# A change to a kernel

A Trainium2 kernel in raw Bass. Each change is traced through the code before it is run; then its result is given, and at the end why.

## The inputs

From the reference program:

~~~python
kernel_name = 'mk_adj_preln_d2_adj_r2_4a706d'
_drawn_inputs = setup_inputs
def setup_inputs(seed: int=0):
    np.random.seed(seed)
    _w = jnp.asarray
    def _rec_inputs():
        import jax
        import jax.numpy as jnp
        _gk = jax.random.key(seed)
        x = -0.0002928 + 1 * jax.random.normal(jax.random.fold_in(_gk, 1), (32, 256, 256), jnp.float32)
        _a = jax.random.bernoulli(jax.random.fold_in(_gk, 2), 0.015625, (32, 256, 256))
        _a = jnp.logical_or(_a, jnp.swapaxes(_a, -1, -2))
        _a = jnp.logical_or(_a, jnp.eye(256, dtype=bool))
        adj = _a.astype(jnp.int32)
        return (x, adj)
    x, adj = _rec_inputs()
    def _L0_gnn_setup():
        import jax, jax.numpy as jnp
        import numpy as np
        ALPHA = 0.2
        def _leaky(x):
            return jnp.where(x >= 0, x, ALPHA * x)
        key = jax.random.key(seed)
        k1, k2, k3, k4 = jax.random.split(key, 4)
        B, N, F_in, F_out = (4, 1024, 256, 256)
        h = jax.random.normal(k1, (B, N, F_in), dtype=jnp.float32)
        W = jax.random.normal(k2, (F_in, F_out), dtype=jnp.float32) * 0.05
        a = jax.random.normal(k3, (2 * F_out, 1), dtype=jnp.float32) * 0.05
        adj = jax.random.randint(k4, (B, N, N), 0, 2, dtype=jnp.int32)
        return {'h': h, 'W': W, 'a': a, 'adj': adj}
    _L0_gnn_all = _L0_gnn_setup()
    _L0_gnn_in = {k: v for k, v in _L0_gnn_all.items() if k in ('W', 'a')}
    del _L0_gnn_all
    def _L1_gnn_setup():
        import jax, jax.numpy as jnp
        import numpy as np
        B, N, H, NH = (8, 512, 256, 8)
        DK = H // NH
        key = jax.random.key(seed)
        ks = jax.random.split(key, 6)
        x = jax.random.normal(ks[0], (B, N, H), dtype=jnp.float32)
        adj = jax.random.randint(ks[1], (B, N, N), 0, 2, dtype=jnp.int32)
        adj = jnp.maximum(adj, jnp.eye(N, dtype=jnp.int32)[None])
        s = 1.0 / np.sqrt(H)
        Wq = jax.random.normal(ks[2], (H, H), dtype=jnp.float32) * s
        Wk = jax.random.normal(ks[3], (H, H), dtype=jnp.float32) * s
        Wv = jax.random.normal(ks[4], (H, H), dtype=jnp.float32) * s
        Wg = jax.random.normal(ks[5], (H, 2 * H), dtype=jnp.float32) * (1.0 / np.sqrt(2 * H))
        bg = jnp.zeros((H,), dtype=jnp.float32)
        return {'x': x, 'adj': adj, 'Wq': Wq, 'Wk': Wk, 'Wv': Wv, 'Wg': Wg, 'bg': bg}
    _L1_gnn_all = _L1_gnn_setup()
    _L1_gnn_in = {k: v for k, v in _L1_gnn_all.items() if k in ('Wq', 'Wk', 'Wv', 'Wg', 'bg')}
    del _L1_gnn_all
    return {'x': x, 'adj': adj, 'L0_gnn_W': _L0_gnn_in['W'], 'L0_gnn_a': _L0_gnn_in['a'], 'L1_gnn_Wq': _L1_gnn_in['Wq'], 'L1_gnn_Wk': _L1_gnn_in['Wk'], 'L1_gnn_Wv': _L1_gnn_in['Wv'], 'L1_gnn_Wg': _L1_gnn_in['Wg'], 'L1_gnn_bg': _L1_gnn_in['bg']}
def setup_inputs(seed=0):
    import zlib
    import numpy as np
    out = dict(_drawn_inputs(seed))
    spreads = {'L1_gnn_bg': (0.0, 0.539)}
    factors = {}
    for name, (base, spread) in spreads.items():
        noise = np.random.default_rng([zlib.crc32(name.encode()), seed]).standard_normal(out[name].shape)
        drawn = base * np.exp(spread * noise) if base else spread * noise
        out[name] = jnp.asarray(drawn.astype(out[name].dtype))
    for name, factor in factors.items():
        out[name] = (out[name] * factor).astype(out[name].dtype)
    return out
~~~

## The kernel

This version passes the check below. Parts that the changes do not touch are left out, as marked.

~~~python
import concourse.bass as bass
from concourse import mybir
from contextlib import ExitStack
def gnn_kernel(nc: bass.Bass, x, adj, w0, a0, wq, wk, wv, wg, bg, out):
    f32, f32r, bf16, i32 = mybir.dt.float32, mybir.dt.float32r, mybir.dt.bfloat16, mybir.dt.int32
    ALU = mybir.AluOpType
    ACT = mybir.ActivationFunctionType
    B, N, F = x.shape
    P = 128
    NH = 8
    DK = F // NH
    PAIRS = B // 2
    T = 2 * N // P
    NT = 2 * N
    FT = F // P
    HG = P // DK
    UN = 2 * NH
    NEG = -1e30
    BIG = 3e38
    SLOPE = 0.2
    EPS = 1e-5
    EMAX = 1e18
# ... lines 23 to 29 stand in the diff
    ctx = ExitStack()
    with ctx:
        def sb(name, shape, dt):
            return ctx.enter_context(nc.sbuf_tensor(name, shape, dt))
# ... lines 34 to 37 left out
        ident = sb("ident", [P, P], f32)
        identb = sb("identb", [P, P], bf16)
        ones = sb("ones", [P, DK], f32)
        w0h, w0l = sb("w0h", [P, FT, F + 2], f32r), sb("w0l", [P, FT, F + 2], f32r)
        wqh, wql = sb("wqh", [P, FT, F], f32r), sb("wql", [P, FT, F], f32r)
        wkh, wkl = sb("wkh", [P, FT, F], f32r), sb("wkl", [P, FT, F], f32r)
        wvh, wvl = sb("wvh", [P, FT, F], f32r), sb("wvl", [P, FT, F], f32r)
        wgh, wgl = sb("wgh", [P, 2 * FT, F], f32r), sb("wgl", [P, 2 * FT, F], f32r)
        nbg = sb("nbg", [P, FT], f32)
        eps = sb("eps", [P, 1], f32)
        tiny = sb("tiny", [1, 64], f32)
        X = sb("X", [P, T, F], f32)
        ADJ = sb("ADJ", [P, T, N], i32)
        CL = sb("CL", [P, T, N], bf16)
        M0 = sb("M0", [P, T, N], bf16)
        M1 = [sb(f"M1_{k}", [P, T, N], bf16) for k in range(2)]
        MN = [sb(f"MN_{k}", [P, T, N], bf16) for k in range(2)]
        XN = sb("XN", [P, T, F], f32)
# ... lines 56 to 61 stand in the diff
        PRQl = sb("PRQl", [P, FT, NT], f32)
        QS = [sb(f"QS_{k}", [P, NH, NT], f32r) for k in range(2)]
        KS = [sb(f"KS_{k}", [P, NH, NT], f32r) for k in range(2)]
        V = [sb(f"V_{k}", [P, T, F], f32) for k in range(2)]
        bst = sb("bst", [P, T, 6], f32)
# ... lines 67 to 70 left out
        ngm = sb("ngm", [P, T], f32)
        rs0 = sb("rs0", [P, T], f32)
        ri0 = sb("ri0", [P, T], f32)
        NM = sb("NM", [P, T, NH], f32)
# ... lines 75 to 77 left out
        C = sb("C", [P, FT, NT], f32)
        Ch, Cl = sb("Ch", [P, FT, NT], f32r), sb("Cl", [P, FT, NT], f32r)
        D = sb("D", [P, FT, NT], f32)
        G = sb("G", [P, FT, NT], f32)
        PR = [[WH[:, :, :].rearrange("p t f -> p (t f)")[:, 0:FT * NT].rearrange("p (f n) -> p f n", f=FT), PRQl[:, :, :]],
# ... lines 83 to 85 left out
        G0, G1, S0, S1, T0, T1, BC, BR = [bank(n) for n in ("G0", "G1", "S0", "S1", "T0", "T1", "BC", "BR")]
        SB, TB = [S0, S1], [T0, T1]
        c_made, w_in, a_in, wa_made, w_tr, w_hi, w_lo, ks_ones, bg_neg = [
            sem(n) for n in ("c_made", "w_in", "a_in", "wa_made", "w_tr", "w_hi", "w_lo", "ks_ones", "bg_neg")]
        x_in, adj_in, out_done = sem("x_in"), sem("adj_in"), sem("out_done")
        stacked = sems("stacked", 2)
        max_in = sems("max_in", 2)
        ln_bst, ln_mv, ln_log, ln_rstd, ln_xn = [sems(n, 2) for n in ("ln_bst", "ln_mv", "ln_log", "ln_rstd", "ln_xn")]
        h_t, h_hi, h_lo = sems("h_t", 4), sems("h_hi", 4), sems("h_lo", 4)
        xn_sub = sem("xn_sub")
        adj_cut, mn_made, adj_t, clt_made, m0_made, m1_made = [
            sem(n) for n in ("adj_cut", "mn_made", "adj_t", "clt_made", "m0_made", "m1_made")]
        wh_mm, wh_out, sib_t, e0_max, e0_nm, e0_ngm, e0_add, e0_leaky, e0_exp, e0_rinv, wh_norm = [
            sem(n) for n in ("wh_mm", "wh_out", "sib_t", "e0_max", "e0_nm", "e0_ngm", "e0_add", "e0_leaky", "e0_exp", "e0_rinv", "wh_norm")]
        hp_mm, hp_relu, hp_x, x1_made = [sem(n) for n in ("hp_mm", "hp_relu", "hp_x", "x1_made")]
        qk_mm, qk_hi, qk_lo = sem("qk_mm"), sem("qk_hi"), sem("qk_lo")
        v_mm, v_out = sem("v_mm"), sem("v_out")
        s_mm, s_max = sems("s_mm", 4), sems("s_max", 4)
        m_t, m_hi, m_lo = sem("m_t"), sem("m_hi"), sem("m_lo")
        st_mm, p_exp = sems("st_mm", 4), sems("p_exp", 4)
        pv_mm = sem("pv_mm")
        r_log, r_inv, c_made_, c_hi, c_lo, d_sub, d_made = [
            sem(n) for n in ("r_log", "r_inv", "c_out", "c_hi", "c_lo", "d_sub", "d_made")]
        z_mm, z_exp = sem("z_mm"), sem("z_exp")
        g_cut, g_log, g_made, gd_made, r_made = [sem(n) for n in ("g_cut", "g_log", "g_made", "gd_made", "r_made")]
        r_t, fin = sem("r_t"), sem("fin")
        def count(pair, k=1, per=1):
# ... lines 113 to 117 left out
        def after(eng, s, pair, k=1, per=1):
            value = count(pair, k, per)
            if value is not None:
                eng.wait_ge(s, value)
        slot = [0]
# ... lines 123 to 141 left out
        def prev(pair, n=1):
            return pair[0], pair[1] - n
# ... lines 144 to 148 left out
        def _(sp):
# ... lines 150 to 152 left out
            sp.dma_start(WH[:, 0:2, 0:F], w0.rearrange("(f p) o -> p f o", p=P)).then_inc(a_in, 16)
            sp.dma_start(E0[:, 2:4, :], a0.rearrange("(j o) u -> u j o", j=2).broadcast_to([P, 2, F])).then_inc(a_in, 16)
            for name, w in (("wq", wq), ("wk", wk), ("wv", wv)):
                sp.dma_start(stage[name], w.rearrange("(f p) c -> p f c", p=P)).then_inc(w_in, 16)
            sp.dma_start(G[:, :, :], wg.rearrange("(f p) c -> p f c", p=P)).then_inc(w_in, 16)
            with nc.allow_non_contiguous_dma(reason="256 numbers, once"):
                sp.dma_start(rstd[:, 0:2], bg.rearrange("(f p) -> p f", p=P)).then_inc(a_in, 16)
# ... lines 160 to 166 stand in the diff
                                sp.dma_start(dst[par][j * DK:(j + 1) * DK, g:NH:HG, :].bitcast(f32),
                                             PR[n][part][g * DK:(g + 1) * DK, :, :]).then_inc(stacked[n], 16)
            def maximum_rows(a, pair, par):
                after(sp, m_hi, pair, a + 1, 2)
                sp.dma_start(QS[par][KR:KR + 1, :, a * N:(a + 1) * N].bitcast(f32), MH[:, :].bitcast(f32)).then_inc(max_in[a], 16)
                after(sp, m_lo, pair, a + 1, 2)
                sp.dma_start(QS[par][KR + 1:KR + 2, :, a * N:(a + 1) * N].bitcast(f32), ML[:, :].bitcast(f32)).then_inc(max_in[a], 16)
            def body(i, par, A, Bs, Cs, more):
                b, c = prev(i), prev(i, 2)
                if A and more:
                    after(sp, adj_cut, i)
                    after(sp, mn_made, i)
                    sp.dma_start(ADJ[:, :, :], adj_v[pair_index(prev(i, -1))]).then_inc(adj_in, 16)
                if Bs:
                    maximum_rows(0, b, 1 - par)
                if Cs:
# ... lines 183 to 189 stand in the diff
                if Bs:
                    maximum_rows(1, b, 1 - par)
                if A:
# ... lines 193 to 195 left out
            sp.wait_ge(out_done, 2 * 16 * PAIRS)
        @block.gpsimd
        def _(pool):
# ... lines 199 to 225 left out
            def body(i, par, A, Bs, Cs, more):
# ... lines 227 to 231 left out
                if A:
                    after(pool, e0_max, i)
                    pool.tensor_tensor(E0[:, :, :], E0[:, :, :], over(WH[:, :, F + 1:F + 2], N), ALU.add).then_inc(e0_add, 1)
# ... lines 235 to 249 stand in the diff
            pipeline(pool, body)
        @block.scalar
        def _(act):
# ... lines 253 to 264 left out
            def inv_std(k, pair):
                after(act, ln_mv[k], pair)
                act.activation(rstd[:, :], mv[:, :, 1], ACT.Ln, bias=eps[:, 0:1]).then_inc(ln_log[k], 1)
                after(act, ln_log[k], pair)
                act.activation(rstd[:, :], rstd[:, :], ACT.Exp, scale=-0.5).then_inc(ln_rstd[k], 1)
            def relu_hi(layer, pair, dst, banks):
                for f in range(FT):
                    after(act, h_t[2 * layer + f], pair)
                    act.activation(dst[:, f, :], banks[f][:, :], ACT.Relu).then_inc(h_hi[2 * layer + f], 1)
            def exps(u, pair):
                unit(act, st_mm, pair, u)
                if u >= PTS:
                    after(act, pv_mm, pair, (u - PTS) // 4 + 1, 4)
                else:
                    after(act, pv_mm, prev(pair), (max(w for w in range(UN) if w % PTS == u)) // 4 + 1, 4)
                act.activation(PT[u % PTS][:, :], TB[u % 2][:, :], ACT.Exp, scale=SCALE).then_inc(p_exp[u % 4], 1)
            def inv_sum(a, pair):
                after(act, pv_mm, pair, 2 * a + 2, 4)
                after(act, c_made_, pair if a else prev(pair), 1 if a else 2, 2)
                act.activation(RI[:, :, :].rearrange("p f n -> p (f n)"), BR[:, :], ACT.Ln).then_inc(r_log, 1)
                after(act, r_log, pair, a + 1, 2)
                act.activation(RI[:, :, :], RI[:, :, :], ACT.Exp, scale=-1.0).then_inc(r_inv, 1)
# ... lines 287 to 363 stand in the diff
            for k in range(2):
                last = dve.memset(KS[k][KR:KM, :, :].bitcast(f32), 1.0)
            last.then_inc(ks_ones, 1)
# ... lines 367 to 372 left out
            for n, (ps, hi, lo) in enumerate(((S0, wqh, wql), (S1, wkh, wkl), (T0, wvh, wvl))):
                dve.wait_ge(w_hi, n + 1)
                dve.tensor_tensor(lo[:, :, :].rearrange("p f o -> p (f o)"), ps[:, :],
                                  hi[:, :, :].rearrange("p f o -> p (f o)").bitcast(f32), ALU.subtract).then_inc(w_lo, 1)
            for n, ps in enumerate((BC, BR)):
                dve.wait_ge(w_hi, 4 + n)
                dve.tensor_tensor(wgl[:, 2 * n:2 * n + 2, :].rearrange("p f o -> p (f o)"), ps[:, :],
                                  wgh[:, 2 * n:2 * n + 2, :].rearrange("p f o -> p (f o)").bitcast(f32), ALU.subtract).then_inc(w_lo, 1)
            dve.wait_ge(w_hi, 6)
# ... lines 382 to 390 stand in the diff
                    last = dve.bn_aggr(mv[:, t, :], bst[:, t, :])
                last.then_inc(ln_mv[k], 1)
            def relu_lo(layer, pair, dst, hi, banks):
                for f in range(FT):
                    after(dve, h_hi[2 * layer + f], pair)
                    dve.scalar_tensor_tensor(out=dst[:, f, :], in0=banks[f][:, :], scalar=0.0, in1=hi[:, f, :].bitcast(f32),
                                             op0=ALU.max, op1=ALU.subtract).then_inc(h_lo[2 * layer + f], 1)
            def score_max(u, pair, par):
                a, h = u // NH, u % NH
                if u == 0:
                    after_apart(dve, of_unit(s_mm, pair, u), (m_t, prev(pair), 2, 2))
                else:
                    after_apart(dve, of_unit(s_mm, pair, u))
                for t in range(2):
                    ps = SB[u % 2][:, t * N:(t + 1) * N]
                    last = dve.tensor_tensor_reduce(out=ps, in0=ps, in1=MN[par][:, 2 * a + t, :],
                                                    scale=-1.0, scalar=BIG, op0=ALU.add, op1=ALU.min,
                                                    accum_out=NM[:, 2 * a + t, h:h + 1])
                last.then_inc(s_max[u % 4], 1)
            def max_parts(a, pair, ps):
                after(dve, m_t, pair, a + 1, 2)
                after(dve, max_in[1 - a], pair if a else prev(pair), 32, 32)
                dve.tensor_copy(MH[:, :], ps[0:NH, 0:N]).then_inc(m_hi, 1)
                after(dve, m_hi, pair, a + 1, 2)
                dve.tensor_tensor(ML[:, :], ps[0:NH, 0:N], MH[:, :].bitcast(f32), ALU.subtract).then_inc(m_lo, 1)
            def attention_out(a, pair):
# ... lines 417 to 456 stand in the diff
                    dve.scalar_tensor_tensor(out=nm0[:, :], in0=mx0[:, :], scalar=-1.0, in1=WH[:, :, F + 1], op0=ALU.mult,
                                             op1=ALU.subtract).then_inc(e0_nm, 1)
# ... lines 459 to 516 stand in the diff
            pe.wait_ge(c_made, 6)
            srcs = ((16, S0, XN[:, 0:2, :]), (32, S1, XN[:, 2:4, :]), (48, T0, E0[:, 0:2, :]),
                    (64, BC, G[:, :, 0:F]), (64, BR, G[:, :, F:2 * F]))
            pe.wait_ge(w_in, 64)
            for _, ps, src in srcs:
                for f in range(FT):
                    for o in range(FT):
                        last = pe.transpose(ps[:, f * F + o * P:f * F + (o + 1) * P], src[:, o, f * P:(f + 1) * P], ident[:, :])
# ... lines 525 to 544 stand in the diff
                    unit(pe, s_max, prev(pair), UN + u - 2)
                for t in range(2):
                    last = pe.matmul(SB[u % 2][:, t * N:(t + 1) * N], QS[par][0:KR, h, a * N + t * P:a * N + (t + 1) * P],
                                     KS[par][0:KR, h, a * N:(a + 1) * N], start=True, stop=True)
                last.then_inc(s_mm[u % 4], 1)
            def scores_t(u, pair, par):
# ... lines 551 to 558 left out
                ps = TB[u % 2]
# ... lines 560 to 565 left out
            def weighted(g, pair, par):
                a, o = g // 2, g % 2
                if o == 0:
                    if a == 0:
                        after(pe, z_exp, prev(pair), 2, 2)
                    else:
                        after(pe, c_made_, pair, 1, 2)
                for rhs_ones in (False, True):
                    ps = BR if rhs_ones else BC
                    for t in range(2):
                        for k in range(HG):
                            u = 4 * g + k
                            if t == 0 and not rhs_ones:
                                unit(pe, p_exp, pair, u)
                            lhs = ones[:, :] if rhs_ones else V[par][:, 2 * a + t, o * P + k * DK:o * P + (k + 1) * DK]
# ... lines 581 to 606 stand in the diff
                    after(pe, adj_cut, i)
# ... lines 608 to 668 stand in the diff
                    after(pe, wh_norm, i)
                    for a in range(2):
# ... lines 671 to 716 stand in the diff
    import numpy as _np
    import concourse.bacc as _bacc
    from concourse import mybir as _mybir
# ... lines 720 to 731 left out
~~~

## The check

Each version is built for the chip and then run in the instruction-level simulator with its race detector on. The run must end, and the outputs must be finite and agree with the reference within bounds. A version can fail by a data race, a semaphore race, a deadlock, NaN or inf, wrong values, a read of memory that it has not written, or a refusal by the build. The simulator fills memory that was never written with NaN and refuses most reads of bytes that still belong to an earlier tile.

## Change 1, to the kernel above

~~~diff
--- before.py
+++ after.py
@@ -23,7 +23,7 @@
     SCALE = float(DK) ** -0.5
     KR = 3 * DK
     KM = KR + 2
-    PTS = 8
+    PTS = 6
     x_v = x.rearrange("(n a) (i p) c -> n p (a i) c", a=2, p=P)
     adj_v = adj.rearrange("(n a) (i p) c -> n p (a i) c", a=2, p=P)
     out_v = out.rearrange("(n a) (i p) c -> n p (a i) c", a=2, p=P)
@@ -56,6 +56,7 @@
         HTh, HTl = sb("HTh", [P, FT, NT], f32r), sb("HTl", [P, FT, NT], f32r)
         WH = sb("WH", [P, T, F + 2], f32)
         E0 = sb("E0", [P, T, N], f32)
+        OUT = sb("OUT", [P, T, F], f32)
         X1 = [sb(f"X1_{k}", [P, T, F], f32) for k in range(2)]
         H2h = [sb(f"H2h_{k}", [P, FT, NT], f32r) for k in range(2)]
         H2l = [sb(f"H2l_{k}", [P, FT, NT], f32r) for k in range(2)]
@@ -160,7 +161,7 @@
             def stack(n, pair, par):
                 dst, rows = ((QS, (0, 0, 1)), (KS, (0, 1, 0)))[n]
                 for part in (0, 1):
-                    after(sp, (qk_hi, qk_lo)[part], pair, 3 + n, 4)
+                    after(sp, (qk_hi, qk_lo)[part], pair, 2 * n + 2, 4)
                     for j in range(3):
                         if rows[j] == part:
                             for g in range(HG):
@@ -183,7 +184,7 @@
                     for h in range(2):
                         after(sp, fin, c, h + 1, 2)
                         sp.dma_start(out_v[pair_index(c)][:, 2 * h:2 * h + 2, :],
-                                     X1[par][:, 2 * h:2 * h + 2, :]).then_inc(out_done, 16)
+                                     OUT[:, 2 * h:2 * h + 2, :]).then_inc(out_done, 16)
                 if A and more:
                     after(sp, hp_x, i, 2, 2)
                     sp.dma_start(X[:, :, :], x_v[pair_index(prev(i, -1))]).then_inc(x_in, 16)
@@ -235,15 +236,10 @@
                     after(pool, e0_rinv, i)
                     pool.tensor_tensor(WH[:, :, 0:F], WH[:, :, 0:F], over(ri0[:, :].rearrange("p (t u) -> p t u", u=1), F),
                                        ALU.mult).then_inc(wh_norm, 1)
-                if Cs:
-                    after(pool, d_made, c, 2, 2)
-                    after(pool, g_made, c)
-                    pool.tensor_tensor(D[:, :, :], D[:, :, :], G[:, :, :], ALU.mult).then_inc(gd_made, 1)
-                if A:
                     after(pool, x_in, i, 16, 16)
                     for h in range(2):
                         after(pool, hp_relu, i, h + 1, 2)
-                        s = X1[par][:, 2 * h:2 * h + 2, :]
+                        s = XN[:, 2 * h:2 * h + 2, :]
                         pool.tensor_tensor(s, s, X[:, 2 * h:2 * h + 2, :], ALU.add).then_inc(hp_x, 1)
                 if Bs:
                     split_c(0, b, 1 - par)
@@ -287,77 +283,89 @@
             def c_high(a, pair):
                 after(act, c_made_, pair, a + 1, 2)
                 act.activation(Ch[:, :, a * N:(a + 1) * N], C[:, :, a * N:(a + 1) * N], ACT.Copy).then_inc(c_hi, 1)
+            def gate_exp(o, pair):
+                after(act, z_mm, pair, o + 1, 2)
+                act.activation(G[:, o, :], (BC, BR)[o][:, :], ACT.Exp, bias=nbg[:, o:o + 1], scale=-1.0).then_inc(z_exp, 1)
+            def gate_log(o, pair):
+                after(act, g_cut, pair, o + 1, 2)
+                act.activation(G[:, o, :], G[:, o, :], ACT.Ln).then_inc(g_log, 1)
+            def gate_inv(o, pair):
+                after(act, g_log, pair, o + 1, 2)
+                act.activation(G[:, o, :], G[:, o, :], ACT.Exp, scale=-1.0).then_inc(g_made, 1)
+            def column_exps(pair):
+                after(act, e0_leaky, pair)
+                for t in range(T):
+                    last = act.activation(E0[:, t, :], E0[:, t, :], ACT.Exp, bias=ngm[:, t:t + 1], accum_out=rs0[:, t:t + 1])
+                last.then_inc(e0_exp, 1)
+            def product_out(t, pair):
+                after(act, wh_mm, pair, t + 1, 4)
+                if t == 0:
+                    after(act, stacked[0], prev(pair), 192, 192)
+                act.activation(WH[:, t, :], (G1, G0)[t % 2][:, 0:F + 2], ACT.Copy).then_inc(wh_out, 1)
             def body(i, par, A, Bs, Cs, more):
                 b, c = prev(i), prev(i, 2)
                 if Cs:
-                    for u in range(NH, NH + 4):
+                    for u in range(NH, NH + 3):
                         exps(u, c)
                 if A:
                     inv_std(0, i)
                 if Cs:
-                    for u in range(NH + 4, UN):
+                    for u in range(NH + 3, UN):
                         exps(u, c)
                 if A:
                     relu_hi(0, i, HTh, (G0, G1))
+                if Cs:
+                    inv_sum(1, c)
+                if A:
                     after(act, adj_t, i)
                     act.activation(M1[par][:, :, :].rearrange("p t n -> p (t n)"), G0[:, :].bitcast(bf16), ACT.Copy).then_inc(clt_made, 1)
                 if Cs:
-                    inv_sum(1, c)
                     c_high(1, c)
                 if A:
                     for t in range(T):
-                        after(act, wh_mm, i, t + 1, 4)
-                        act.activation(WH[:, t, :], (G0, G1)[t % 2][:, 0:F + 2], ACT.Copy).then_inc(wh_out, 1)
-                if Cs:
-                    for o in range(FT):
-                        after(act, z_mm, c, o + 1, 2)
-                        act.activation(G[:, o, :], (BC, BR)[o][:, :], ACT.Exp, bias=nbg[:, o:o + 1], scale=-1.0).then_inc(z_exp, 1)
+                        product_out(t, i)
+                if Cs:
+                    gate_exp(0, c)
+                    gate_log(0, c)
+                    gate_inv(0, c)
+                if A:
+                    column_exps(i)
+                if Cs:
+                    gate_exp(1, c)
                 if Bs:
                     exps(0, b)
+                if Cs:
+                    gate_log(1, c)
+                if Bs:
                     exps(1, b)
-                if A:
-                    after(act, e0_leaky, i)
-                    for t in range(T):
-                        last = act.activation(E0[:, t, :], E0[:, t, :], ACT.Exp, bias=ngm[:, t:t + 1], accum_out=rs0[:, t:t + 1])
-                    last.then_inc(e0_exp, 1)
+                if Cs:
+                    gate_inv(1, c)
                 if Bs:
                     exps(2, b)
-                if Cs:
-                    after(act, g_cut, c)
-                    act.activation(G[:, :, :], G[:, :, :], ACT.Ln).then_inc(g_log, 1)
-                if Bs:
                     exps(3, b)
-                if Cs:
-                    after(act, g_log, c)
-                    act.activation(G[:, :, :], G[:, :, :], ACT.Exp, scale=-1.0).then_inc(g_made, 1)
-                if A:
-                    if Bs:
-                        exps(4, b)
-                    after(act, out_done, c, 32, 32)
+                if A:
                     for h in range(2):
                         after(act, hp_mm, i, h + 1, 2)
-                        act.activation(X1[par][:, 2 * h:2 * h + 2, :].rearrange("p t f -> p (t f)"), (G1, G0)[h][:, :], ACT.Relu,
+                        act.activation(XN[:, 2 * h:2 * h + 2, :].rearrange("p t f -> p (t f)"), (G0, G1)[h][:, :], ACT.Relu,
                                        scale=1.0 - SLOPE).then_inc(hp_relu, 1)
-                    if Bs:
-                        for u in range(5, NH):
-                            exps(u, b)
-                    inv_std(1, i)
-                elif Bs:
+                if Bs:
                     for u in range(4, NH):
                         exps(u, b)
+                if A:
+                    inv_std(1, i)
+                    relu_hi(1, i, H2h[par], (G0, G1))
                 if Bs:
                     inv_sum(0, b)
-                    c_high(0, b)
-                if A:
-                    relu_hi(1, i, H2h[par], (G1, G0))
-                    for n, kind in enumerate((0, 1, "v", "v", 2, 3)):
-                        ps = (G0, G1)[n % 2]
-                        if kind == "v":
-                            after(act, v_mm, i, n - 1, 2)
-                            act.activation(V[par][:, 2 * n - 4:2 * n - 2, :].rearrange("p t f -> p (t f)"), ps[:, :], ACT.Copy).then_inc(v_out, 1)
-                        else:
-                            after(act, qk_mm, i, kind + 1, 4)
-                            act.activation(PR[kind % 2][0][:, kind // 2, :].bitcast(f32r), ps[:, :], ACT.Copy).then_inc(qk_hi, 1)
+                for n in range(4):
+                    if A:
+                        after(act, qk_mm, i, n + 1, 4)
+                        act.activation(PR[n // 2][0][:, n % 2, :].bitcast(f32r), (G0, G1)[n % 2][:, :], ACT.Copy).then_inc(qk_hi, 1)
+                    if n == 0 and Bs:
+                        c_high(0, b)
+                if A:
+                    for n in range(2):
+                        after(act, v_mm, i, n + 1, 2)
+                        act.activation(V[par][:, 2 * n:2 * n + 2, :].rearrange("p t f -> p (t f)"), (G0, G1)[n][:, :], ACT.Copy).then_inc(v_out, 1)
             pipeline(act, body)
         @block.vector
         def _(dve):
@@ -382,9 +390,11 @@
             dve.wait_ge(wa_made, 4)
             dve.tensor_tensor(w0l[:, :, :], WH[:, 0:2, :], w0h[:, :, :].bitcast(f32), ALU.subtract).then_inc(w_lo, 1)
             dve.wait_ge(bg_neg, 1)
-            def stats(k, src, pair):
-                for t in range(T):
+            def stats(k, src, pair, tiles):
+                for t in tiles:
                     last = dve.bn_stats(bst[:, t, :], src[:, t, :])
+                if t < T - 1:
+                    return
                 last.then_inc(ln_bst[k], 1)
                 after_apart(dve, (ln_bst[k], pair), (ln_xn[1 - k], pair if k else prev(pair)))
                 for t in range(T):
@@ -417,40 +427,59 @@
                 after(dve, r_inv, pair, a + 1, 2)
                 after(dve, z_mm, prev(pair), 2, 2)
                 if a == 0:
-                    after(dve, r_made, prev(pair))
+                    after(dve, r_made, prev(pair), 2, 2)
                     after(dve, c_lo, prev(pair), 2, 2)
                 dve.tensor_tensor(C[:, :, a * N:(a + 1) * N], BC[:, :].rearrange("p (f n) -> p f n", f=FT), RI[:, :, :],
                                   ALU.mult).then_inc(c_made_, 1)
+            def gate_cut(o, pair):
+                after(dve, z_exp, pair, o + 1, 2)
+                dve.tensor_scalar(G[:, o, :], G[:, o, :], EMAX, 1.0, ALU.min, ALU.add).then_inc(g_cut, 1)
+            def mix(o, pair):
+                after(dve, d_made, pair, 2, 2)
+                after(dve, g_made, pair, o + 1, 2)
+                dve.tensor_tensor(D[:, o, :], D[:, o, :], G[:, o, :], ALU.mult).then_inc(gd_made, 1)
+                after(dve, gd_made, pair, o + 1, 2)
+                dve.tensor_tensor(D[:, o, :], D[:, o, :], C[:, o, :], ALU.add).then_inc(r_made, 1)
+            def output(h, pair, par):
+                after(dve, r_t, pair, h + 1, 2)
+                if h == 0:
+                    after(dve, out_done, prev(pair), 32, 32)
+                dve.tensor_tensor(OUT[:, 2 * h:2 * h + 2, :].rearrange("p t f -> p (t f)"), (G0, G1)[h][:, :],
+                                  X1[par][:, 2 * h:2 * h + 2, :].rearrange("p t f -> p (t f)"), ALU.add).then_inc(fin, 1)
+            def residual(h, pair, par):
+                after(dve, hp_x, pair, h + 1, 2)
+                dve.scalar_tensor_tensor(out=X1[par][:, 2 * h:2 * h + 2, :].rearrange("p t f -> p (t f)"), in0=(G0, G1)[h][:, :],
+                                         scalar=SLOPE, in1=XN[:, 2 * h:2 * h + 2, :].rearrange("p t f -> p (t f)"),
+                                         op0=ALU.mult, op1=ALU.add).then_inc(x1_made, 1)
             def body(i, par, A, Bs, Cs, more):
                 b, c = prev(i), prev(i, 2)
-                if A:
+                bp = 1 - par
+                if A:
+                    after(dve, x_in, i, 16, 16)
+                    stats(0, X, i, range(T))
                     after(dve, adj_in, i, 16, 16)
                     after(dve, adj_t, b)
                     dve.tensor_scalar(CL[:, :, :], ADJ[:, :, :], 1.0, -1.0, ALU.min, ALU.max).then_inc(adj_cut, 1)
                     for u in range(UN - 4, UN):
                         unit(dve, s_max, c, u)
                     dve.tensor_scalar(MN[par][:, :, :], ADJ[:, :, :], 0.0, NEG, ALU.is_equal, ALU.mult).then_inc(mn_made, 1)
-                    after(dve, x_in, i, 16, 16)
-                    stats(0, X, i)
-                if Bs:
-                    after(dve, mn_made, b)
-                    for u in range(0, NH):
-                        score_max(u, b, 1 - par)
-                if A:
                     relu_lo(0, i, HTl, HTh, (G0, G1))
+                if Cs:
+                    attention_out(1, c)
+                if A:
                     after(dve, clt_made, i)
                     dve.tensor_scalar(M0[:, :, :], M1[par][:, :, :], 0.0, NEG, ALU.is_le, ALU.mult).then_inc(m0_made, 1)
-                if Cs:
-                    attention_out(1, c)
-                if Bs:
-                    max_parts(0, b, G1)
+                if Bs:
+                    after(dve, mn_made, b)
+                    for u in range(0, 4):
+                        score_max(u, b, bp)
                 if A:
                     after(dve, m0_made, i)
                     dve.tensor_scalar(M1[par][:, :, :], M1[par][:, :, :], 0.0, NEG, ALU.is_equal, ALU.mult).then_inc(m1_made, 1)
                     after_apart(dve, (sib_t, i))
                     for t in range(T):
                         a = t // 2
-                        last = dve.tensor_tensor_reduce(out=E0[:, t, :], in0=G0[:, a * N:(a + 1) * N], in1=M0[:, t, :], scale=1.0,
+                        last = dve.tensor_tensor_reduce(out=E0[:, t, :], in0=G1[:, a * N:(a + 1) * N], in1=M0[:, t, :], scale=1.0,
                                                         scalar=-BIG, op0=ALU.add, op1=ALU.max, accum_out=mx0[:, t:t + 1])
                     last.then_inc(e0_max, 1)
                     after(dve, e0_max, i)
@@ -459,58 +488,61 @@
                     after(dve, e0_nm, i)
                     dve.scalar_tensor_tensor(out=ngm[:, :], in0=nm0[:, :], scalar=SLOPE, in1=nm0[:, :], op0=ALU.mult,
                                              op1=ALU.min).then_inc(e0_ngm, 1)
+                if Bs:
+                    for u in range(4, NH):
+                        score_max(u, b, bp)
+                if A:
                     after(dve, e0_ngm, i)
                     after(dve, e0_add, i)
                     e0 = E0[:, :, :].rearrange("p t n -> p (t n)")
                     dve.scalar_tensor_tensor(out=e0, in0=e0, scalar=SLOPE, in1=e0, op0=ALU.mult, op1=ALU.max).then_inc(e0_leaky, 1)
-                if Cs:
-                    after(dve, z_exp, c, 2, 2)
-                    dve.tensor_scalar(G[:, :, :], G[:, :, :], EMAX, 1.0, ALU.min, ALU.add).then_inc(g_cut, 1)
-                if Bs:
-                    for u in (NH, NH + 1, NH + 2):
-                        score_max(u, b, 1 - par)
+                if Bs:
+                    max_parts(0, b, S0)
+                if Cs:
+                    gate_cut(0, c)
+                    mix(0, c)
                 if A:
                     after(dve, e0_exp, i)
                     dve.reciprocal(ri0[:, :], rs0[:, :]).then_inc(e0_rinv, 1)
-                if Bs:
-                    score_max(NH + 3, b, 1 - par)
-                if Cs:
-                    after(dve, gd_made, c)
-                    dve.tensor_tensor(D[:, :, :], D[:, :, :], C[:, :, :], ALU.add).then_inc(r_made, 1)
-                    for h in range(2):
-                        after(dve, r_t, c, h + 1, 2)
-                        s = X1[par][:, 2 * h:2 * h + 2, :].rearrange("p t f -> p (t f)")
-                        dve.tensor_tensor(s, (G1, G0)[h][:, :], s, ALU.add).then_inc(fin, 1)
-                if A:
-                    for h in range(2):
-                        after(dve, hp_x, i, h + 1, 2)
-                        s = X1[par][:, 2 * h:2 * h + 2, :].rearrange("p t f -> p (t f)")
-                        dve.scalar_tensor_tensor(out=s, in0=(G1, G0)[h][:, :], scalar=SLOPE, in1=s, op0=ALU.mult,
-                                                 op1=ALU.add).then_inc(x1_made, 1)
+                if Cs:
+                    gate_cut(1, c)
+                if Bs:
+                    for u in range(NH, NH + 4):
+                        score_max(u, b, bp)
+                if Cs:
+                    mix(1, c)
+                    output(0, c, par)
+                    output(1, c, par)
+                if Bs:
+                    score_max(NH + 4, b, bp)
+                    score_max(NH + 5, b, bp)
+                if A:
+                    residual(0, i, par)
+                    after(dve, x1_made, i, 1, 2)
+                    stats(1, X1[par], i, (0, 1))
+                    residual(1, i, par)
                     after(dve, x1_made, i, 2, 2)
-                    stats(1, X1[par], i)
-                if Bs:
-                    score_max(NH + 4, b, 1 - par)
-                    score_max(NH + 5, b, 1 - par)
-                if A:
-                    after(dve, h_t[1], i)
+                    stats(1, X1[par], i, (2, 3))
+                if Bs:
+                    score_max(NH + 6, b, bp)
+                if A:
                     after(dve, ln_rstd[1], i)
                     for t in range(T):
                         last = dve.tensor_scalar(XN[:, t, :], X1[par][:, t, :], mv[:, t, 0:1], rstd[:, t:t + 1], ALU.subtract, ALU.mult)
                     last.then_inc(ln_xn[1], 1)
                 if Bs:
-                    score_max(NH + 6, b, 1 - par)
-                    score_max(NH + 7, b, 1 - par)
-                    attention_out(0, b)
-                if A:
-                    relu_lo(1, i, H2l[par], H2h[par], (G1, G0))
-                if Bs:
-                    max_parts(1, b, G1)
-                if A:
-                    for u in range(4):
+                    score_max(NH + 7, b, bp)
+                if A:
+                    relu_lo(1, i, H2l[par], H2h[par], (G0, G1))
+                if Bs:
+                    max_parts(1, b, S0)
+                for u in range(4):
+                    if A:
                         after(dve, qk_hi, i, u + 1, 4)
-                        dve.tensor_tensor(PR[u % 2][1][:, u // 2, :].bitcast(f32r), (G0, G1)[u % 2][:, :],
-                                          PR[u % 2][0][:, u // 2, :], ALU.subtract).then_inc(qk_lo, 1)
+                        dve.tensor_tensor(PR[u // 2][1][:, u % 2, :].bitcast(f32r), (G0, G1)[u % 2][:, :],
+                                          PR[u // 2][0][:, u % 2, :], ALU.subtract).then_inc(qk_lo, 1)
+                    if u == 0 and Bs:
+                        attention_out(0, b)
             pipeline(dve, body)
         @block.tensor
         def _(pe):
@@ -525,20 +557,28 @@
                 last.then_inc(w_tr, 1)
             pe.wait_ge(w_lo, 6)
             pe.wait_ge(ks_ones, 1)
-            def split(ps, lh, ll, rh, rl, first, end):
-                pe.matmul(ps, lh, rh, start=first, stop=False)
-                pe.matmul(ps, lh, rl, start=False, stop=False)
-                return pe.matmul(ps, ll, rh, start=False, stop=end)
-            def feature_transposes(layer, banks):
-                for f in range(FT):
-                    for t in range(T):
-                        last = pe.transpose(banks[f][:, t * P:(t + 1) * P], XN[:, t, f * P:(f + 1) * P], ident[:, :])
-                    last.then_inc(h_t[2 * layer + f], 1)
+            def split(ps, tiles, first, end, lo_ready=None):
+                late = 3 if lo_ready is None or lo_ready[0] == "rhs" else 1
+                early, later = ((0, 2), (1, 2)) if late == 3 else ((0, 2), (0, 3)), (0, 3) if late == 3 else (1, 2)
+                for n, tile in enumerate(tiles):
+                    for m, (l, r) in enumerate(early):
+                        pe.matmul(ps, tile[l], tile[r], start=first and n == 0 and m == 0, stop=False)
+                if lo_ready is not None:
+                    lo_ready[1]()
+                for n, tile in enumerate(tiles):
+                    last = pe.matmul(ps, tile[later[0]], tile[later[1]], start=False, stop=end and n == len(tiles) - 1)
+                return last
+            def feature_transposes(layer, f, ps):
+                for t in range(T):
+                    last = pe.transpose(ps[:, t * P:(t + 1) * P], XN[:, t, f * P:(f + 1) * P], ident[:, :])
+                last.then_inc(h_t[2 * layer + f], 1)
             def scores(u, pair, par):
                 a, h = u // NH, u % NH
                 if u == 0:
                     for s in stacked:
                         after(pe, s, pair, 192, 192)
+                if u % NH == 0:
+                    after(pe, m_lo, pair if u else prev(pair), 1 if u else 2, 2)
                 if u >= 2:
                     unit(pe, s_max, pair, u - 2)
                 else:
@@ -581,26 +621,36 @@
                             last = pe.matmul(ps[k * DK:(k + 1) * DK, o * N:(o + 1) * N], lhs, PT[u % PTS][:, t * N:(t + 1) * N],
                                              start=(t == 0), stop=(t == 1))
                 last.then_inc(pv_mm, 1)
-            def max_transposes(a, pair, ps):
+            def max_transposes(a, pair):
                 for u in range(NH * a + 4, NH * a + NH):
                     unit(pe, s_max, pair, u)
                 for t in range(2):
-                    last = pe.transpose(ps[0:NH, t * P:(t + 1) * P], NM[:, 2 * a + t, :], ident[:, :])
+                    last = pe.transpose(S0[0:NH, t * P:(t + 1) * P], NM[:, 2 * a + t, :], ident[:, :])
                 last.then_inc(m_t, 1)
+            def gate(o, half, par, lo_ready=None):
+                hi, lo = (H2h[par], H2l[par]) if half == "x" else (Ch, Cl)
+                k = FT if half == "x" else 0
+                return split((BC, BR)[o][:, :], [(wgh[:, f + k, o * P:(o + 1) * P], wgl[:, f + k, o * P:(o + 1) * P],
+                                                  hi[:, f, :], lo[:, f, :]) for f in range(FT)],
+                             half == "x", half == "c", lo_ready)
+            def products(t, pair):
+                s = slice(t * P, (t + 1) * P)
+                split((G1, G0)[t % 2][:, 0:F + 2], [(HTh[:, f, s], HTl[:, f, s], w0h[:, f, :], w0l[:, f, :]) for f in range(FT)],
+                      True, True).then_inc(wh_mm, 1)
             def body(i, par, A, Bs, Cs, more):
                 b, c = prev(i), prev(i, 2)
-                for n in range(NH + 2):
-                    if Cs and n < NH:
-                        scores_t(NH + n, c, par)
-                    if Bs and n >= 2:
-                        scores(n - 2, b, 1 - par)
-                    if Cs and n == 5:
-                        after(pe, v_out, c, 2, 2)
-                        weighted(2, c, par)
+                bp = 1 - par
+                if Cs:
+                    for u in range(NH, UN):
+                        scores_t(u, c, par)
+                        if u == NH + 5:
+                            after(pe, v_out, c, 2, 2)
+                            weighted(2, c, par)
                 if A:
                     after(pe, ln_xn[0], i)
-                    after(pe, qk_lo, b, 4, 4)
-                    feature_transposes(0, (G0, G1))
+                    for f in range(FT):
+                        after(pe, v_out, b, f + 1, 2)
+                        feature_transposes(0, f, (G0, G1)[f])
                 if Cs:
                     weighted(3, c, par)
                 if A:
@@ -608,61 +658,59 @@
                     after(pe, h_lo[0], i)
                     for t in range(T):
                         for j in range(2):
-                            slot = ((t // 2) * 2 + j) * N + (t % 2) * P
-                            last = pe.transpose(G0[:, :].bitcast(bf16)[:, slot:slot + P], CL[:, t, j * P:(j + 1) * P], identb[:, :])
+                            at = ((t // 2) * 2 + j) * N + (t % 2) * P
+                            last = pe.transpose(G0[:, :].bitcast(bf16)[:, at:at + P], CL[:, t, j * P:(j + 1) * P], identb[:, :])
                     last.then_inc(adj_t, 1)
-                    after(pe, h_lo[1], i)
-                if Bs:
-                    if not A:
-                        after(pe, qk_lo, b, 4, 4)
-                    max_transposes(0, b, G1)
-                if A:
-                    after(pe, clt_made, i)
-                    for t in range(T):
-                        if t == 1 and Bs:
-                            after(pe, m_lo, b, 1, 2)
-                        if t >= 2:
+                for t in range(T):
+                    if A:
+                        if t == 0:
+                            after(pe, h_lo[1], i)
+                        elif t == 1:
+                            after(pe, clt_made, i)
+                        else:
                             after(pe, wh_out, i, t - 1, 4)
-                        for f in range(FT):
-                            last = split((G0, G1)[t % 2][:, 0:F + 2], HTh[:, f, t * P:(t + 1) * P], HTl[:, f, t * P:(t + 1) * P],
-                                         w0h[:, f, :], w0l[:, f, :], f == 0, f == FT - 1)
-                        last.then_inc(wh_mm, 1)
+                        products(t, i)
+                    if Bs:
+                        scores(t, b, bp)
+                if A:
                     for t in range(T):
                         after(pe, wh_out, i, max(t + 1, 3), 4)
-                        last = pe.transpose(G0[:, t * P:(t + 1) * P], WH[:, t, F:F + 1].broadcast_to([P, P]), ident[:, :])
+                        last = pe.transpose(G1[:, t * P:(t + 1) * P], WH[:, t, F:F + 1].broadcast_to([P, P]), ident[:, :])
                     last.then_inc(sib_t, 1)
+                if Bs:
+                    scores(4, b, bp)
+                    scores(5, b, bp)
                 if Cs:
                     after(pe, c_made_, c, 2, 2)
-                    def gate(o, half):
-                        hi, lo = (H2h[par], H2l[par]) if half == "x" else (Ch, Cl)
-                        for f in range(FT):
-                            k = f + (FT if half == "x" else 0)
-                            last = split((BC, BR)[o][:, :], wgh[:, k, o * P:(o + 1) * P], wgl[:, k, o * P:(o + 1) * P],
-                                         hi[:, f, :], lo[:, f, :], half == "x" and f == 0, half == "c" and f == FT - 1)
-                        return last
-                    gate(0, "x")
-                    gate(1, "x")
-                    after(pe, c_lo, c, 2, 2)
-                    gate(0, "c").then_inc(z_mm, 1)
-                    gate(1, "c").then_inc(z_mm, 1)
+                    gate(0, "x", par)
+                if Bs:
+                    scores(6, b, bp)
+                    scores(7, b, bp)
+                if Cs:
+                    after(pe, c_hi, c, 2, 2)
+                    gate(0, "c", par, ("rhs", lambda: after(pe, c_lo, c, 2, 2))).then_inc(z_mm, 1)
+                if Bs:
+                    max_transposes(0, b)
+                if Cs:
+                    gate(1, "x", par)
+                    gate(1, "c", par).then_inc(z_mm, 1)
                 if Bs:
                     for n in range(4):
-                        scores_t(n, b, 1 - par)
-                        scores(NH + n, b, 1 - par)
+                        scores_t(n, b, bp)
+                        scores(NH + n, b, bp)
                     after(pe, v_out, b, 2, 2)
-                    weighted(0, b, 1 - par)
-                if Cs:
-                    after(pe, r_made, c)
-                    if A:
-                        after(pe, wh_out, i, 4, 4)
-                    elif Bs:
-                        after(pe, m_lo, b, 1, 2)
+                    weighted(0, b, bp)
+                if Cs:
                     for h in range(2):
-                        if h == 1 and A:
+                        if h == 0:
+                            after(pe, r_made, c, 2, 2)
+                            if A:
+                                after(pe, wh_out, i, 4, 4)
+                        elif A:
                             after(pe, e0_max, i)
                         for t in (2 * h, 2 * h + 1):
                             for f in range(FT):
-                                last = pe.transpose((G1, G0)[h][:, (t % 2) * F + f * P:(t % 2) * F + (f + 1) * P],
+                                last = pe.transpose((G0, G1)[h][:, (t % 2) * F + f * P:(t % 2) * F + (f + 1) * P],
                                                     D[:, f, t * P:(t + 1) * P], ident[:, :])
                         last.then_inc(r_t, 1)
                 if A:
@@ -671,46 +719,41 @@
                         after(pe, fin, c, a + 1, 2)
                         for t in range(2):
                             for j in range(2):
-                                last = pe.matmul((G1, G0)[a][:, t * F:(t + 1) * F], E0[:, 2 * a + j, t * P:(t + 1) * P],
+                                last = pe.matmul((G0, G1)[a][:, t * F:(t + 1) * F], E0[:, 2 * a + j, t * P:(t + 1) * P],
                                                  WH[:, 2 * a + j, 0:F], start=(j == 0), stop=(j == 1))
                         last.then_inc(hp_mm, 1)
                 if Bs:
                     for n in range(4, NH):
-                        scores_t(n, b, 1 - par)
-                        scores(NH + n, b, 1 - par)
-                    weighted(1, b, 1 - par)
+                        scores_t(n, b, bp)
+                        scores(NH + n, b, bp)
+                    weighted(1, b, bp)
                 if A:
                     after(pe, ln_xn[1], i)
-                    after(pe, x1_made, i, 2, 2)
-                    feature_transposes(1, (G1, G0))
-                    after(pe, h_lo[2], i)
-                if Bs:
-                    if not A:
-                        after(pe, fin, c, 1, 2)
-                    max_transposes(1, b, G1)
-                if A:
-                    after(pe, h_lo[3], i)
-                    for n, kind in enumerate((0, 1, "v", "v", 2, 3)):
-                        ps = (G0, G1)[n % 2]
-                        if kind == 1 and Bs:
-                            after(pe, m_lo, b, 2, 2)
-                        if n in (2, 3):
+                    for f in range(FT):
+                        after(pe, x1_made, i, f + 1, 2)
+                        feature_transposes(1, f, (G0, G1)[f])
+                if Bs:
+                    max_transposes(1, b)
+                if A:
+                    after(pe, h_hi[2], i)
+                    after(pe, h_hi[3], i)
+                    for n in range(4):
+                        ps, o = (G0, G1)[n % 2], n % 2
+                        if n < 2:
+                            after(pe, h_lo[2 + n], i)
+                        else:
                             after(pe, qk_lo, i, n - 1, 4)
-                        if n in (4, 5):
-                            after(pe, v_out, i, n - 3, 2)
-                        if kind == "v":
-                            for t in (2 * n - 4, 2 * n - 3):
-                                for f in range(FT):
-                                    last = split(ps[:, (t % 2) * F:(t % 2 + 1) * F], H2h[par][:, f, t * P:(t + 1) * P],
-                                                 H2l[par][:, f, t * P:(t + 1) * P], wvh[:, f, :], wvl[:, f, :], f == 0, f == FT - 1)
-                            last.then_inc(v_mm, 1)
-                        else:
-                            o = kind // 2
-                            wh_, wl_ = ((wqh, wql), (wkh, wkl))[kind % 2]
-                            for f in range(FT):
-                                last = split(ps[:, :], wh_[:, f, o * P:(o + 1) * P], wl_[:, f, o * P:(o + 1) * P],
-                                             H2h[par][:, f, :], H2l[par][:, f, :], f == 0, f == FT - 1)
-                            last.then_inc(qk_mm, 1)
+                        wh_, wl_ = ((wqh, wql), (wkh, wkl))[n // 2]
+                        split(ps[:, :], [(wh_[:, f, o * P:(o + 1) * P], wl_[:, f, o * P:(o + 1) * P], H2h[par][:, f, :], H2l[par][:, f, :])
+                                         for f in range(FT)], True, True,
+                              ("rhs", lambda: after(pe, h_lo[3], i)) if n == 0 else None).then_inc(qk_mm, 1)
+                    for n in range(2):
+                        after(pe, qk_lo, i, n + 3, 4)
+                        for t in (2 * n, 2 * n + 1):
+                            s = slice(t * P, (t + 1) * P)
+                            last = split((G0, G1)[n][:, (t % 2) * F:(t % 2 + 1) * F],
+                                         [(H2h[par][:, f, s], H2l[par][:, f, s], wvh[:, f, :], wvl[:, f, :]) for f in range(FT)], True, True)
+                        last.then_inc(v_mm, 1)
             pipeline(pe, body)
 _INS = ["x", "adj", "L0_gnn_W", "L0_gnn_a", "L1_gnn_Wq", "L1_gnn_Wk", "L1_gnn_Wv", "L1_gnn_Wg", "L1_gnn_bg"]
 def kernel(**inputs):
~~~

### Trace

1. The hunks, in order.
- `PTS` 8 to 6: PT ring depth.
- `OUT` added, [P, T, F] f32.
- `stack` waits `2 * n + 2`; the store reads `OUT`.
- Pool: the `gd_made` multiply is removed and `hp_x` adds into `XN`.
- ACT: gate chain per half, `column_exps`, `product_out` with a `stacked[0]` wait, relu into `XN`, new order, V copies after all four Q/K copies.
- DVE: `stats` in pieces; `gate_cut`, `mix`, `output`, `residual`; G1 instead of G0 for the sibling scores; `max_parts` reads S0.
- PE: `split` regrouped, products spread over G1/G0, `max_transposes` into S0, gates split, Q/K/V order changed.

2. Space: `OUT` adds 4*256*4 = 4096 bytes per partition. Two PT tiles go. Each is read to column 2*256 = 512 beside f32 V and `ones`, so at f32 that is 2*2048 = 4096 bytes. The PT declaration is left out, but the net growth is near zero.

3. Ring of 6. `exps(6)` needs group (6-6)//4+1 = 1, and slot 0 held u=0, group 0. `exps(13)` needs 2, as u=7 is in group 1; `exps(15)` needs 3, as u=9 is in group 2. For u=0 the last user is 12, count 4; for u=4 it is 10, count 3. Can this block? PE runs `weighted(0)` after `scores_t(3)`, `weighted(1)` after `scores_t(7)`, `weighted(2)` after u == 13. `weighted(2)` needs exps 8 to 11, which need only groups 0 and 1. `exps(14)` then finds group 2 issued. No cycle.

4. Q/K order. n=0,1 are Q halves, n=2,3 K halves, in `PR[n // 2]` on both engines. `stack(0)` waits 2 and `stack(1)` waits 4 of 4, which matches. Banks: n=0 to G0 after `h_hi[2]`, `h_hi[3]`, `h_lo[2]`; its low term waits `h_lo[3]` through the lambda. n=1 to G1 follows `h_lo[3]`; n=2,3 wait `qk_lo` 1, 2; V waits 3, 4. The next trip's transposes wait `v_out` f+1.

5. `split`: the assignment parses as two conditionals. Early terms are (0,2),(1,2), later (0,3): hi*hi, lo*hi, hi*lo as before. `start` is true once and the bank stays with one group, so the Trainium skill's PSUM rule about `first_mm` clearing the whole bank on its quadrants is respected. The second V half starts after the first half's group has ended.

6. Is WH overwritten while SP still stacks Q from it? Formerly `scores(0)` waited for `stacked` before the products. Now `products(0)` precedes it, but `after(act, stacked[0], prev(pair), 192, 192)` guards the first WH write. E0 is written after `sib_t`, which follows `scores(0..3)`, which waited for both `stacked`. G is written after a gate that follows `scores(5)`. The second PR pair is in lines left out; XN's layer-0 writer is too.

7. G0/G1 in a trip: adj transposes in G0 after `h_lo[0]`; product 0 in G1 after `h_lo[1]`; product 1 in G0 after `clt_made`; 2 and 3 after `wh_out` 1, 2. Sibling transposes go to G1 with `max(t + 1, 3)`: t=0 waits for 3, so tile 2 has left G1. D goes to G0 after `wh_out` 4, to G1 after `e0_max`. `hp_mm` a=0,1 wait `fin` 1, 2. The layer-1 transposes wait `x1_made` 1, 2. Each bank has its last reader named.

8. The removed drain wait `after(pe, fin, c, 1, 2)`: in the final trip D goes to G0 again while an earlier `output` may read it? PE waits `r_made` c 2, incremented by a DVE instruction queued behind that `output`. The skill calls the VectorE queue strict FIFO. The old code likewise had only `r_made` for its second bank in that trip; it is no proof, but DVE finishes the earlier read before a later result is signalled. In the trip before that, `v_out` b 2 covers it.

9. S0: `max_transposes(0)` runs after `s_max` 4 to 7. `scores(8)` waits `m_lo` pair 1 and `scores(0)` waits `m_lo` of the previous pair, 2. `scores(9)` uses S1 and waits for `s_max` 7. No score lands on S0 before `max_parts` finished with it. NM is rewritten at u == 0 only after `m_t` 2.

10. `XN` as residual buffer: relu writes after `hp_mm`, behind the layer-0 transposes on PE. Pool adds, `residual` waits `hp_x`, and the layer-1 write comes after `x1_made` 2. So the dropped `h_t[1]` wait is covered. X1[par]'s old data is read by `output(c)`; `fin` leads to `hp_mm`, relu, `hp_x`, then `residual` overwrites it.

11. `OUT`: `output(0)` waits `out_done` of `prev(c)`, 32 of 32, both stores; SP waits `fin` per half. Closed both ways.

12. `mix`: `d_made` 2 follows pool's reading of C, hence C is ready; `g_made` o+1; `gd_made` o+1 orders its own result. `attention_out(0, b)` waits `r_made` c 2. Does pool's `split_c(0, b)` overwrite D under PE's transposes? It needs `c_made_` b 1, issued by DVE after both `output` calls waited `r_t`. Closed. Both operands lie in SBUF, legal for VectorE.

13. Counters: `g_cut`, `g_log`, `g_made`, `gd_made`, `r_made` now count two per pair, and every printed wait uses 2. `stats(1, …, (0, 1))` returns before the increment, so `ln_bst[1]` stays one per pair.

14. Deadlock, middle trip.
- ACT: exps 8..15 c, relu, `inv_sum(1)`, `clt_made`, `c_high(1)`. DVE gives `relu_lo`, then `attention_out(1)`, before waiting for `clt_made`. No cycle.
- `wh_out` then feeds PE's products 2, 3; DVE takes `score_max(0..3)` after `m0_made`, needing only `clt_made` and PE.
- ACT waits in `gate_log(0)` for `gate_cut(0)`: DVE first needs `e0_add` and `max_parts(0)`, neither needing ACT again; PE's `max_transposes(0)` comes after `gate(0, "c")`, needing `c_hi` and `c_lo`. `split_c(1, c)` sits in lines left out.
- `column_exps` needs `e0_leaky`, already issued before `gate_cut(0)`. `gate_exp(1)` needs `z_mm` 2, PE free to go on.
- `exps(3)` needs `scores(10)` to pass, hence `score_max(8)`, after `gate_cut(1)`, which needs only `z_exp` 2.
- `mix(1)` needs `gate_inv(1)`, after `exps(1)`; fine. `score_max(12)` follows `output`; PE issues `scores(12)` after `hp_mm`, which needs `fin`. `exps(4)` follows relu; `scores(14)` needs `s_max` 12, issued before `residual`.
- End: ACT's first `qk_hi`, then `c_high(0, b)`; DVE's first `qk_lo`, then `attention_out(0, b)`, whose `r_inv` comes from `inv_sum(0)` issued earlier.
First trips lack Bs/Cs and only drop waits; the last has Cs alone.

15. Weighing. No fault was followed to a failure. The riskiest new access is WH written by `product_out` before `scores(0)`, closed by the `stacked[0]` wait; next is the G0 reuse in the drain, closed by `r_made`. Left-out pool lines and PR[1] keep some doubt. The forecast is a pass.

Verdict before the run: it passes the check (chance of passing: 80 in 100).

### Result

The version passed the check.

## Why change 1 passed

A near version failed with a data race:

~~~text
RaceCondition: Single-core race (core 0)
WRITE(WH) without proper synchronization with prior op READ(WH) that updates stacked0 to 80, but this WRITE only waited on stacked0 >= 0. The prior op is SDMA packets on HWDGE queue of SP (qSPDynamicHW) engines 0,1,2,3,4,5,6,7,8,9,10,11,12,13,14,15 (#15 on engine 0).
Prior Instruction I-71 :  SP DMACopy out=[dt.float32@QS_0_set+131072:[[4096, 32], [2048, 2], [1, 512]]] in=[dt.float32@WH_set:[[1032, 32], [512, 2], [1, 512]]] queue=qSPDynamicHW mode=Copy oob_is_err=True cce_op=AluOpType.bypass single_packet=False ant_dge_precooked=False  update:S[stacked0]+=16
[cut]
~~~

From that version to this one:

~~~diff
--- before.py
+++ after.py
@@ -300,4 +300,6 @@
             def product_out(t, pair):
                 after(act, wh_mm, pair, t + 1, 4)
+                if t == 0:
+                    after(act, stacked[0], prev(pair), 192, 192)
                 act.activation(WH[:, t, :], (G1, G0)[t % 2][:, 0:F + 2], ACT.Copy).then_inc(wh_out, 1)
             def body(i, par, A, Bs, Cs, more):
~~~

The easiest break is the move of `products(0)` ahead of `scores(0, b, bp)`. In the old order PE ran `scores` first, and its `u == 0` branch waits both `stacked` at 192. Only then did the products run whose `wh_mm` lets ACT write `WH`. In the new order ACT could copy a product into `WH` while SP's stacking copies still read the previous pair's Q high part, which `PR[0][0]` places in `WH`.

`product_out` restores the order itself: at `t == 0` it waits `stacked[0]` of `prev(pair)` at 192. That is all of Q's stacking: three `j` times four `g` give 12 copies, and 12 × 16 = 192. Tiles 1 to 3 follow on the same ACT queue.

The near version differs only by this wait. Its message names a `WRITE(WH)` that waited on `stacked0 >= 0`, against I-71, an SP copy from `WH` that takes `stacked0` to 80. That is the fifth copy, `j` = 1, `g` = 0, into partition 32 of `QS_0`: 131072 / 4096 = 32. The writing instruction is cut from the message. The wait added stands directly before the ACT copy in `product_out` and clears the race. At `t == 0` that copy is the only printed `WH` write that no longer follows `scores(0, b, bp)`.

That the write must be ordered after the copy that takes `stacked0` to 80 comes from the message. That a wait on `stacked0` must be for the full count follows from the DMA page of the Trainium skill, where only a copy's full 16 means that all its data has landed.

On a chip. No chip run of this version is shown, and a pass in the simulator leaves that open.

The trace in hindsight. The forecast was right. Step 6 decided it: it asked whether `WH` is overwritten under SP's stacking and closed that with the `stacked[0]` wait, the very line whose removal fails in the near version. One step misplaces a wait: step 8 ties the removed `after(pe, fin, c, 1, 2)` to D's reuse of G0 in the final trip. The old code placed it under `if Bs:` and `if not A:`, before `max_transposes(1, b, G1)`, so it guarded G1, and it could go because that transpose now writes S0. The reuse of G0 in the final trip had no `fin` wait before either. The recounts agree: ring counts 1, 2, 3, 4 and 3 in step 3, 4096 bytes in step 2, and two increments per pair in step 13. Step 12's account of `d_made` and `split_c` rests on left-out Pool lines, step 2 on an unseen `PT` declaration, and step 6 left `PR[1]` open. The pass settles those doubts for the simulator's check; it does not establish the exact unseen waits.

To carry over. When a reorder moves work ahead of an instruction whose wait also protected a buffer still read by DMA, check that the buffer's first new writer waits for the full count of those copies, itself or through another engine's wait and signal, as `E0` does through `sib_t`.
